# A change to a kernel

A Trainium2 kernel in Tile for eight cores. Each change is traced through the code before it is run; then its result is given, and at the end why.

## The inputs

From the reference program:

~~~python
kernel_name = 'mk_flamingo_gated_d1_seqx_r4_51d8a4'
~~~

The reference program's inputs, by name, type and shape, before any split over the cores:

~~~text
x: bfloat16 [16, 256, 256]
ctx_1024: bfloat16 [16, 256, 256]
g_xattn: bfloat16 [1]
g_ffn: bfloat16 [1]
L0_xattn_Wq: bfloat16 [256, 256]
L0_xattn_bq: bfloat16 [256]
L0_xattn_Wk: bfloat16 [256, 256]
L0_xattn_bk: bfloat16 [256]
L0_xattn_Wv: bfloat16 [256, 256]
L0_xattn_bv: bfloat16 [256]
L0_ffn_router_kernel_DE: bfloat16 [256, 8]
L0_ffn_kernel_gating_EDF: bfloat16 [8, 256, 512]
L0_ffn_kernel_up_EDF: bfloat16 [8, 256, 512]
L0_ffn_kernel_down_EFD: bfloat16 [8, 512, 256]
~~~

## The kernel

This version passes the check below.

~~~python
import concourse.bass as bass
import concourse.tile as tile
from concourse import mybir
F32 = mybir.dt.float32
BF16 = mybir.dt.bfloat16
AF = mybir.ActivationFunctionType
OP = mybir.AluOpType
AX = mybir.AxisListType
PSUM = bass.MemoryType.PSUM
P = 128
D = 256
H = 16
HD = 16
E = 8
F = 512
C = 128
EPS = 1e-5
def input_shard_spec():
    ax = ("core_a", "core_b", "hbm")
    return {"x": (ax, None, None), "ctx_1024": (ax, None, None)}
def kernel(tc, ins, outs):
    nc = tc.nc
    x, ctx = ins["x"], ins["ctx_1024"]
    out = outs[0]
    from contextlib import ExitStack
    I32 = mybir.dt.int32
    U32 = mybir.dt.uint32
    F16 = mybir.dt.float16
    ET = mybir.EngineType
    with ExitStack() as st:
        const = st.enter_context(tc.tile_pool(name="const", bufs=1))
        wpool = st.enter_context(tc.tile_pool(name="wpool", bufs=1))
        act = st.enter_context(tc.tile_pool(name="act", bufs=1))
        work = st.enter_context(tc.tile_pool(name="work", bufs=2))
        ps_m = st.enter_context(tc.tile_pool(name="ps_m", bufs=2, space=PSUM))
        ps_x = tc.tile_pool(name="ps_x", bufs=1, space=PSUM)
        ps_xp = ps_x.__enter__()
        def ctile(pool, shape, dt, name):
            return pool.tile(shape, dt, name=name, tag=name)
        def wtile(shape, dt, name, bufs=2):
            return work.tile(shape, dt, name=name, tag=name, bufs=bufs)
        def psum_m(shape, dt):
            return ps_m.tile(shape, dt, name="pm", tag="m")
        xbank = [ps_xp.tile([P, 512], F32, name=f"xb{i}", tag=f"xb{i}") for i in range(6)]
        xt = ctile(act, [P, 2, 2, D], BF16, "xt")
        ct = ctile(act, [P, 2, 2, D], BF16, "ct")
        brow = ctile(const, [2, H, 32], BF16, "brow")
        gt = ctile(const, [P, 2], BF16, "gt")
        bvb = ctile(const, [P, D], BF16, "bvb")
        wr = ctile(const, [P, 2, E], BF16, "wr")
        w_in = {n: ctile(wpool, [P, 2, D], BF16, "raw" + n) for n in ("Wk", "Wq", "Wv")}
        wqp = ctile(wpool, [P, 2, H, 32], BF16, "wqp")
        wkp = ctile(wpool, [P, 2, H, 32], BF16, "wkp")
        wvT = ctile(wpool, [P, 2, D], BF16, "wvT")
        ident = ctile(const, [P, P], BF16, "ident")
        mhalf = ctile(const, [P, 2], F32, "mhalf")
        va = ctile(act, [P, 2, 2, H, HD + 1], BF16, "va")
        tg = ctile(const, [P, 2], F32, "tg")
        dume = ctile(const, [P, 1], F32, "dume")
        warm = ctile(const, [P, 512], BF16, "warm")
        bqk = ctile(const, [P, 4, 2], F32, "bqk")
        cT = ctile(act, [P, 2, 4, P], BF16, "cT")
        xnT = ctile(act, [P, 2, 4, P], BF16, "xnT")
        qT = ctile(act, [P, 2, 4, 2 * P], BF16, "qT")
        kT = ctile(act, [P, 2, 4, 2 * P], BF16, "kT")
        x1 = ctile(act, [P, 2, 2, D], F32, "x1")
        mine = ctile(act, [P, 2, 2, D], BF16, "mine")
        xb = ctile(act, [P, 2, 2, D], F32, "xb")
        tbv = ctile(const, [P, D], F32, "tbv")
        identf = ctile(const, [P, P], F32, "identf")
        onesf = ctile(const, [P, P], F32, "onesf")
        tri = ctile(const, [P, P], BF16, "tri")
        ones = ctile(const, [P, P], BF16, "ones")
        iotac = ctile(const, [P, C], BF16, "iotac")
        iota8 = ctile(const, [P, E], F32, "iota8")
        wrc = ctile(const, [P, 2, E], F32, "wrc")
        wrf = ctile(const, [P, 2, E], F32, "wrf")
        V, A, T, G = nc.vector, nc.scalar, nc.tensor, nc.gpsimd
        MS = tc.manual_schedule(engines={ET.PE, ET.Activation, ET.DVE, ET.Pool, ET.SP})
        MS.__enter__()
        def ldw(eng, n):
            eng.dma_start(out=w_in[n][:], in_=ins["L0_xattn_" + n].rearrange("(k p) d -> p k d", p=P))
        def ldx(b):
            nc.sync.dma_start(out=xt[:, b], in_=x[b].rearrange("(p j) d -> p j d", j=2))
        def ldc(b):
            nc.sync.dma_start(out=ct[:, b], in_=ctx[b].rearrange("(p j) d -> p j d", j=2))
        V.memset(warm[:], 1.0)
        V.memset(brow[:], 0.0)
        V.memset(wkp[:], 0.0)
        V.memset(wqp[:], 0.0)
        V.memset(dume[:], 0.0)
        ldx(0)
        ldw(A, "Wk")
        ldc(0)
        ldw(A, "Wq")
        G.memset(ident[:], 0.0)
        G.affine_select(out=ident[:], in_=ident[:], compare_op=OP.not_equal, fill=1.0, base=0,
                        pattern=[[-1, P]], channel_multiplier=1)
        G.memset(mhalf[:], -0.5)
        nc.sync.dma_start(out=brow[0:1, :, 0:HD], in_=ins["L0_xattn_bq"].rearrange("(o h i) -> o h i", o=1, h=H))
        nc.sync.dma_start(out=brow[1:2, :, 0:HD], in_=ins["L0_xattn_bk"].rearrange("(o h i) -> o h i", o=1, h=H))
        A.activation(dume[:], dume[:], AF.Exp)
        ldw(nc.sync, "Wv")
        nc.sync.dma_start(out=gt[:, 0:1], in_=ins["g_xattn"][:].partition_broadcast(P))
        ldx(1)
        ldc(1)
        nc.sync.dma_start(out=bvb[:], in_=ins["L0_xattn_bv"][:].partition_broadcast(P))
        nc.sync.dma_start(out=wr[:], in_=ins["L0_ffn_router_kernel_DE"].rearrange("(k p) e -> p k e", p=P))
        nc.sync.dma_start(out=gt[:, 1:2], in_=ins["g_ffn"][:].partition_broadcast(P))
        wg, wu, wd = [], [], []
        for e in range(E):
            g_ = ctile(wpool, [P, 2, F], BF16, f"wg{e}")
            u_ = ctile(wpool, [P, 2, F], BF16, f"wu{e}")
            d_ = ctile(wpool, [P, 4, D], BF16, f"wd{e}")
            nc.sync.dma_start(out=g_[:], in_=ins["L0_ffn_kernel_gating_EDF"][e].rearrange("(k p) f -> p k f", p=P))
            nc.sync.dma_start(out=u_[:], in_=ins["L0_ffn_kernel_up_EDF"][e].rearrange("(k p) f -> p k f", p=P))
            nc.sync.dma_start(out=d_[:], in_=ins["L0_ffn_kernel_down_EFD"][e].rearrange("(k p) d -> p k d", p=P))
            wg.append(g_)
            wu.append(u_)
            wd.append(d_)
        def vcopy(out, in_):
            V.tensor_copy(out=out, in_=in_)
        def acopy(out, in_):
            A.copy(out=out, in_=in_)
        def ln_stats(srcs, tagp):
            n = len(srcs)
            mv = wtile([P, n, 2], F32, "mv" + tagp)
            bs = wtile([P, n, 6], F32, "bs" + tagp)
            for i, s in enumerate(srcs):
                V.bn_stats(out=bs[:, i], in_=s)
            for i, s in enumerate(srcs):
                V.bn_aggr(out=mv[:, i, :], in_=bs[:, i])
            ve = wtile([P, n], F32, "ve" + tagp)
            V.tensor_scalar(out=ve[:], in0=mv[:, :, 1], scalar1=EPS, scalar2=None, op0=OP.add)
            rs = wtile([P, n], F32, "rs" + tagp)
            G.tensor_tensor(out=rs[:], in0=ve[:], in1=mhalf[:, 0:n], op=OP.pow)
            return mv, rs
        def ln_apply(dst, srcs, mv, rs):
            for j, s in enumerate(srcs):
                V.tensor_scalar(out=dst[:, j], in0=s, scalar1=mv[:, j, 0:1], scalar2=rs[:, j:j + 1],
                                op0=OP.subtract, op1=OP.mult)
        def w_transposes(n, dst, ev):
            pt = psum_m([P, 2, D], BF16)
            for dk in range(2):
                for ek in range(2):
                    T.transpose(out=pt[:, dk, ek * P:(ek + 1) * P], in_=w_in[n][:, ek, dk * P:(dk + 1) * P],
                                identity=ident[:])
            if n == "Wv":
                ev(out=dst[:], in_=pt[:])
            else:
                ev(out=dst[:, :, :, 0:HD], in_=pt[:].rearrange("p k (h i) -> p k h i", h=H))
        def xpose(src, b, dst, ev):
            pt = psum_m([P, 2, 2, P], BF16)
            for j in range(2):
                for dk in range(2):
                    T.transpose(out=pt[:, dk, j], in_=src[:, j, dk * P:(dk + 1) * P], identity=ident[:])
            ev(out=dst[:, :, 2 * b:2 * b + 2], in_=pt[:])
        def proj(b, dst, wp, src, bi, alloc, g0, ng, engs):
            pp = alloc([P, ng, 2 * P], F32)
            for gg in range(ng):
                g = g0 + gg
                for dk in range(2):
                    T.matmul(pp[:, gg], lhsT=wp[:, dk, 4 * g:4 * g + 4].rearrange("p h i -> p (h i)"),
                             rhs=src[:, dk, 2 * b:2 * b + 2].rearrange("p j t -> p (j t)"),
                             start=(dk == 0), stop=(dk == 1))
            for gg in range(ng):
                g = g0 + gg
                if engs[gg] == "v":
                    V.tensor_scalar(out=dst[:, b, g], in0=pp[:, gg], scalar1=bqk[:, g, bi:bi + 1],
                                    scalar2=None, op0=OP.add)
                else:
                    A.activation(dst[:, b, g], pp[:, gg], AF.Identity, bias=bqk[:, g, bi:bi + 1])
        def vproj(b):
            pv = psum_m([P, 2, D], F32)
            for j in range(2):
                for dk in range(2):
                    T.matmul(pv[:, j], lhsT=cT[:, dk, 2 * b + j], rhs=wvT[:, dk], start=(dk == 0), stop=(dk == 1))
            V.tensor_scalar(out=va[:, b, :, :, 0:HD], in0=pv[:].rearrange("p j (h i) -> p j h i", h=H),
                            scalar1=tg[:, 0:1], scalar2=None, op0=OP.mult)
        for i in range(5):
            T.matmul(xbank[4][:], lhsT=warm[:, 0:P], rhs=warm[:], start=True, stop=True)
        def xtile(i, bf):
            t = xbank[i]
            return lambda shape, dt: t[:].rearrange("p (g t) -> p g t", g=2)
        mv0, rs0 = ln_stats([xt[:, 0, j] for j in range(2)], "1")
        w_transposes("Wk", wkp, vcopy)
        xpose(ct[:, 0], 0, cT, acopy)
        w_transposes("Wq", wqp, acopy)
        pb = psum_m([P, 4, 2], BF16)
        for g in range(4):
            T.transpose(out=pb[:, g, :], in_=brow[:, 4 * g:4 * g + 4, :].rearrange("o h i -> o (h i)"),
                        identity=ident[0:2, 0:2])
        xn0 = wtile([P, 2, D], BF16, "xn")
        ln_apply(xn0, [xt[:, 0, j] for j in range(2)], mv0, rs0)
        vcopy(out=bqk[:], in_=pb[:])
        proj(0, kT, wkp, cT, 1, xtile(2, 0), 0, 2, "aa")
        xpose(xn0, 0, xnT, vcopy)
        proj(0, kT, wkp, cT, 1, xtile(3, 0), 2, 2, "vv")
        proj(0, qT, wqp, xnT, 0, xtile(0, 0), 0, 2, "av")
        proj(0, qT, wqp, xnT, 0, xtile(1, 0), 2, 2, "av")
        ps_x.__exit__(None, None, None)
        ps_o = st.enter_context(tc.tile_pool(name="ps_o", bufs=1, space=PSUM, reuse_waits="tile"))
        ps_s = tc.tile_pool(name="ps_s", bufs=2, space=PSUM, reuse_waits="tile")
        ps_sp = ps_s.__enter__()
        def psum_s(shape, dt=F32):
            return ps_sp.tile(shape, dt, name="sc", tag="sc")
        def psum_o(shape=(P, 2, 512)):
            return ps_o.tile(list(shape), F32, name="po", tag="po")
        w_transposes("Wv", wvT, vcopy)
        G.memset(va[:, :, :, :, HD:HD + 1], 1.0)
        G.tensor_copy(out=identf[:], in_=ident[:])
        G.memset(onesf[:], 1.0 / D)
        G.memset(tri[:], 1.0)
        G.affine_select(out=tri[:], in_=tri[:], compare_op=OP.is_gt, fill=0.0, base=0,
                        pattern=[[1, P]], channel_multiplier=-1)
        G.affine_select(out=tri[:], in_=tri[:], compare_op=OP.not_equal, fill=512.0, base=0,
                        pattern=[[-1, P]], channel_multiplier=1)
        G.memset(ones[:], 1.0)
        G.iota(iotac[:], pattern=[[1, C]], base=0, channel_multiplier=0, allow_small_or_imprecise_dtypes=True)
        G.iota(iota8[:], pattern=[[1, E]], base=0, channel_multiplier=0, allow_small_or_imprecise_dtypes=True)
        po = {}
        def scores(b, hp):
            g, hh = divmod(hp * 2, 4)
            sc = psum_s([P, 2, 2, 2 * P])
            for kt in range(2):
                for i in range(2):
                    r = 32 * (hh + i)
                    T.matmul(sc[:, i, kt], lhsT=kT[r:r + 32, b, g, kt * P:(kt + 1) * P],
                             rhs=qT[r:r + 32, b, g, :], start=True, stop=True)
            pr = wtile([P, 2, 2, 2 * P], BF16, "pr", 3)
            A.activation(pr[:], sc[:], AF.Exp, scale=0.25)
            return pr
        def av(b, hp, pr):
            if hp == 0:
                po[b] = psum_o()
            pov = po[b][:, :, 0:H * (HD + 1)].rearrange("p j (h i) -> p j h i", h=H)
            for i in range(2):
                h = hp * 2 + i
                for j in range(2):
                    for kt in range(2):
                        T.matmul(pov[:, j, h], lhsT=pr[:, i, kt, j * P:(j + 1) * P], rhs=va[:, b, kt, h],
                                 start=(kt == 0), stop=(kt == 1))
        def attn_out(b):
            pov = po[b][:, :, 0:H * (HD + 1)].rearrange("p j (h i) -> p j h i", h=H)
            rl = wtile([P, 2, H], F32, "rl")
            V.reciprocal(out=rl[:], in_=pov[:, :, :, HD])
            at = wtile([P, 2, H, HD], F32, "at")
            V.tensor_tensor(out=at[:], in0=pov[:, :, :, 0:HD],
                            in1=rl[:].unsqueeze(3).to_broadcast([P, 2, H, HD]), op=OP.mult)
            V.tensor_tensor(out=x1[:, b], in0=at[:].rearrange("p j h i -> p j (h i)"), in1=xb[:, b], op=OP.add)
        def route_steps(b, big):
            R = {}
            def s0():
                ptf = psum_m([P, 2, 2, P], F32)
                for j in range(2):
                    for dk in range(2):
                        T.transpose(out=ptf[:, dk, j], in_=x1[:, b, j, dk * P:(dk + 1) * P], identity=identf[:])
                x1T = wtile([P, 2, 2, P], F32, "x1T")
                big(out=x1T[:], in_=ptf[:])
                R["x1T"] = x1T
                R["mv"], R["rs"] = ln_stats([x1[:, b, j] for j in range(2)], "2")
            def s1():
                pl = psum_m([P, 2, E], F32)
                for j in range(2):
                    for dk in range(2):
                        T.matmul(pl[:, j], lhsT=R["x1T"][:, dk, j], rhs=wrc[:, dk], start=(dk == 0), stop=(dk == 1))
                lg = wtile([P, 2, E], F32, "lg")
                vcopy(out=lg[:], in_=pl[:])
                mx = wtile([P, 2, 8], F32, "mx")
                ix = wtile([P, 2, 8], U32, "ix")
                for j in range(2):
                    V.max(out=mx[:, j], in_=lg[:, j])
                for j in range(2):
                    V.max_index(out=ix[:, j], in_max=mx[:, j], in_values=lg[:, j])
                ixf = wtile([P, 2, 2], F32, "ixf")
                vcopy(out=ixf[:], in_=ix[:, :, 0:2])
                E12 = wtile([P, 2, 2, E], F32, "E12")
                V.tensor_tensor(out=E12[:].rearrange("p j k e -> p (j k) e"),
                                in0=iota8[:].unsqueeze(1).to_broadcast([P, 4, E]),
                                in1=ixf[:].rearrange("p j k -> p (j k)").unsqueeze(2).to_broadcast([P, 4, E]),
                                op=OP.is_equal)
                m2 = wtile([P, 2, E], BF16, "m2")
                V.tensor_tensor(out=m2[:], in0=E12[:, :, 0], in1=E12[:, :, 1], op=OP.add)
                hi = wtile([P, 2, D], BF16, "hi")
                ln_apply(hi, [x1[:, b, j] for j in range(2)], R["mv"], R["rs"])
                zz = wtile([P, 2, 8], F32, "zz")
                G.tensor_tensor(out=zz[:], in0=mx[:], in1=mx[:, :, 0:1].to_broadcast([P, 2, 8]), op=OP.subtract)
                G.tensor_tensor(out=zz[:], in0=zz[:], in1=R["rs"][:].unsqueeze(2).to_broadcast([P, 2, 8]), op=OP.mult)
                R.update(m2=m2, E12=E12, hi=hi, zz=zz)
            def s2():
                m2 = R["m2"]
                pp = psum_m([P, 3, E], F32)
                T.matmul(pp[:, 0], lhsT=tri[:], rhs=m2[:, 0], start=True, stop=True)
                T.matmul(pp[:, 1], lhsT=ones[:], rhs=m2[:, 0], start=True, stop=False)
                T.matmul(pp[:, 1], lhsT=tri[:], rhs=m2[:, 1], start=False, stop=True)
                for j in range(2):
                    T.matmul(pp[:, 2], lhsT=ones[:], rhs=m2[:, j], start=(j == 0), stop=(j == 1))
                pos = wtile([P, 3, E], F32, "pos")
                V.tensor_scalar(out=pos[:], in0=pp[:], scalar1=-512.0, scalar2=None, op0=OP.add)
                nn = wtile([1, E], I32, "nn")
                V.tensor_scalar(out=nn[:], in0=pos[0:1, 2], scalar1=512.0, scalar2=None, op0=OP.add)
                S = wtile([P, 2, E, C], BF16, "S")
                for e in range(E):
                    for j in range(2):
                        V.tensor_scalar(out=S[:, j, e], in0=iotac[:], scalar1=pos[:, j, e:e + 1], scalar2=None,
                                        op0=OP.is_equal)
                R.update(pos=pos, nn=nn, S=S)
            def s3():
                tz = wtile([P, 2, 8], F32, "tz")
                A.activation(tz[:], R["zz"][:], AF.Tanh, scale=0.5)
                dn = wtile([P, 2, 8], F32, "dn")
                V.tensor_scalar(out=dn[:], in0=tz[:], scalar1=-1.0, scalar2=1.0, op0=OP.mult, op1=OP.add)
                V.reciprocal(out=dn[:], in_=dn[:])
                es = wtile([P, 2, 8], F32, "es")
                V.scalar_tensor_tensor(out=es[:], in0=tz[:], scalar=1.0, in1=dn[:], op0=OP.add, op1=OP.mult)
                p1 = wtile([P, 2], F32, "p1")
                V.tensor_reduce(out=p1[:], in_=es[:], axis=AX.X, op=OP.add)
                V.reciprocal(out=p1[:], in_=p1[:])
                dd = wtile([P, 2], F32, "dd")
                V.scalar_tensor_tensor(out=dd[:], in0=es[:, :, 1], scalar=-1.0, in1=p1[:], op0=OP.add, op1=OP.mult)
                R["dd"] = dd
            def s4():
                th = wtile([P, 2], F32, "th")
                A.activation(th[:], R["dd"][:], AF.Tanh, scale=-0.5)
                w12 = wtile([P, 2, 2], F32, "w12")
                G.tensor_scalar(out=w12[:, :, 0], in0=th[:], scalar1=0.5, scalar2=0.5, op0=OP.mult, op1=OP.add)
                G.tensor_scalar(out=w12[:, :, 1], in0=th[:], scalar1=-0.5, scalar2=0.5, op0=OP.mult, op1=OP.add)
                wa = wtile([P, 2, 2, E], F32, "wa")
                G.tensor_tensor(out=wa[:].rearrange("p j k e -> p (j k) e"),
                                in0=R["E12"][:].rearrange("p j k e -> p (j k) e"),
                                in1=w12[:].rearrange("p j k -> p (j k)").unsqueeze(2).to_broadcast([P, 4, E]),
                                op=OP.mult)
                wt = wtile([P, 2, E], BF16, "wt")
                G.tensor_tensor(out=wt[:], in0=wa[:, :, 0], in1=wa[:, :, 1], op=OP.add)
                R["wt"] = wt
            return R, [s0, s1, s2, s3, s4]
        def gather(R, eg, evs):
            if eg == 0:
                R["xg"] = wtile([P, 2, E, C], BF16, "xg")
            for m in range(2):
                pg = psum_m([P, 4, C], F32)
                for j in range(2):
                    T.matmul(pg[:].rearrange("p e c -> p (e c)"), lhsT=R["hi"][:, j, m * P:(m + 1) * P],
                             rhs=R["S"][:, j, 4 * eg:4 * eg + 4].rearrange("p e c -> p (e c)"),
                             start=(j == 0), stop=(j == 1))
                evs[m](out=R["xg"][:, m, 4 * eg:4 * eg + 4], in_=pg[:])
        def slot_weights(R):
            pw = psum_m([P, E], F32)
            for e in range(E):
                for j in range(2):
                    T.matmul(pw[:, e:e + 1], lhsT=R["S"][:, j, e], rhs=R["wt"][:, j, e:e + 1],
                             start=(j == 0), stop=(j == 1))
            R["wsl"] = wtile([P, E], F32, "wsl")
            vcopy(out=R["wsl"][:], in_=pw[:])
        def scat_t(R, eg, ev):
            if eg == 0:
                R["ST"] = wtile([P, E, 2, P], BF16, "ST")
            pt = psum_m([P, 4, 2, P], BF16)
            for ei in range(4):
                for j in range(2):
                    T.transpose(out=pt[:, ei, j], in_=R["S"][:, j, 4 * eg + ei], identity=ident[:])
            ev(out=R["ST"][:, 4 * eg:4 * eg + 4], in_=pt[:])
        def ffn_in(R, e):
            pgu = [psum_f([P, 4, C], "fg"), psum_f([P, 4, C], "fu")]
            for gu, w in ((0, wg), (1, wu)):
                for f in range(4):
                    for dk in range(2):
                        T.matmul(pgu[gu][:, f], lhsT=w[e][:, dk, f * P:(f + 1) * P], rhs=R["xg"][:, dk, e],
                                 start=(dk == 0), stop=(dk == 1))
            sg = wtile([P, 4, C], BF16, "sg", 3)
            A.activation(sg[:], pgu[0][:], AF.Silu)
            hT = wtile([P, 4, C], BF16, "hT", 3)
            V.tensor_tensor(out=hT[:], in0=pgu[1][:], in1=sg[:], op=OP.mult)
            return hT
        def ffn_out(R, e, hT):
            if e == 0:
                R["ys"] = wtile([P, E, D], BF16, "ys")
            py = psum_m([P, D], F32)
            for f in range(4):
                T.matmul(py[:], lhsT=hT[:, f], rhs=wd[e][:, f], start=(f == 0), stop=(f == 3))
            A.activation(R["ys"][:, e], py[:], AF.Copy, scale=R["wsl"][:, e:e + 1])
        def scatter(R, e):
            if e == 0:
                R["pf"] = psum_o()
            for j in range(2):
                T.matmul(R["pf"][:, j, 0:D], lhsT=R["ST"][:, e, j], rhs=R["ys"][:, e], start=(e == 0), stop=(e == E - 1))
        def finish(b, R):
            for j in range(2):
                V.scalar_tensor_tensor(out=mine[:, b, j], in0=R["pf"][:, j, 0:D], scalar=tg[:, 1:2], in1=x1[:, b, j],
                                       op0=OP.mult, op1=OP.add)
        mv1 = {}
        def b1_ln():
            mv1["s"] = ln_stats([xt[:, 1, j] for j in range(2)], "1")
        def b1_xn():
            mv1["xn"] = wtile([P, 2, D], BF16, "xn")
            ln_apply(mv1["xn"], [xt[:, 1, j] for j in range(2)], *mv1["s"])
        def xb_prep():
            G.tensor_scalar(out=tbv[:], in0=bvb[:], scalar1=tg[:, 0:1], scalar2=None, op0=OP.mult)
            for b in range(2):
                for j in range(2):
                    G.tensor_tensor(out=xb[:, b, j], in0=xt[:, b, j], in1=tbv[:], op=OP.add)
            G.tensor_copy(out=wrf[:], in_=wr[:])
        def router_centre():
            pwm = psum_m([P, E], F32)
            for dk in range(2):
                T.matmul(pwm[:], lhsT=onesf[:], rhs=wrf[:, dk], start=(dk == 0), stop=(dk == 1))
            V.tensor_tensor(out=wrc[:], in0=wrf[:], in1=pwm[:].unsqueeze(1).to_broadcast([P, 2, E]), op=OP.subtract)
        R0, r0 = route_steps(0, vcopy)
        R1, r1 = route_steps(1, acopy)
        def tanh0():
            A.activation(tg[:, 0:1], gt[:, 0:1], AF.Tanh)
        fill = {
            0: [tanh0, lambda: vproj(0), b1_ln],
            1: [xb_prep, lambda: xpose(ct[:, 1], 1, cT, vcopy)],
            2: [b1_xn, lambda: proj(1, kT, wkp, cT, 1, psum_m, 0, 2, "vv")],
            3: [lambda: xpose(mv1["xn"], 1, xnT, vcopy)],
            4: [lambda: proj(1, kT, wkp, cT, 1, psum_m, 2, 2, "vv")],
            5: [lambda: proj(1, qT, wqp, xnT, 0, psum_m, 0, 2, "vv")],
            6: [lambda: proj(1, qT, wqp, xnT, 0, psum_m, 2, 2, "vv"), lambda: vproj(1)],
            7: [lambda: attn_out(0)],
            8: [router_centre],
            9: [],
            10: [r0[0]],
            11: [],
            12: [r0[1]],
            13: [],
            14: [r0[2]],
            15: [r0[3]],
        }
        prs = {}
        N = 16
        prs[0] = scores(0, 0)
        for p in range(N):
            if p + 1 < N:
                prs[p + 1] = scores((p + 1) // 8, (p + 1) % 8)
            if p == 0:
                for f in fill[0]:
                    f()
            av(p // 8, p % 8, prs.pop(p))
            if p > 0:
                for f in fill[p]:
                    f()
        ps_s.__exit__(None, None, None)
        ps_f = st.enter_context(tc.tile_pool(name="ps_f", bufs=2, space=PSUM, reuse_waits="tile"))
        def psum_f(shape, tag):
            return ps_f.tile(shape, F32, name=tag, tag=tag)
        r0[4]()
        A.activation(tg[:, 1:2], gt[:, 1:2], AF.Tanh)
        gather(R0, 0, (vcopy, acopy))
        attn_out(1)
        gather(R0, 1, (vcopy, acopy))
        r1[0]()
        slot_weights(R0)
        def moe(b, R, fill):
            hs = {}
            for s in range(E + 2):
                if s < E:
                    hs[s] = ffn_in(R, s)
                for f in fill.get(s, ()):
                    f()
                if 0 <= s - 1 < E:
                    ffn_out(R, s - 1, hs.pop(s - 1))
                if 0 <= s - 2 < E:
                    scatter(R, s - 2)
            finish(b, R)
        moe(0, R0, {
            0: [lambda: scat_t(R0, 0, vcopy)],
            1: [r1[1], lambda: scat_t(R0, 1, acopy)],
            2: [],
            3: [r1[2]],
            4: [r1[3]],
            5: [r1[4]],
            6: [lambda: gather(R1, 0, (vcopy, acopy))],
            7: [lambda: gather(R1, 1, (vcopy, acopy)), lambda: slot_weights(R1)],
        })
        moe(1, R1, {
            0: [lambda: scat_t(R1, 0, vcopy)],
            1: [lambda: scat_t(R1, 1, acopy)],
        })
        MS.__exit__(None, None, None)
        every = ctile(act, [P, 8, 1024], BF16, "every")
        with tc.collective(replica_groups=[list(range(8))], shared_outs=[every[:]], sems=1) as cc:
            (recv,) = cc.sems
            cc.remote_dma_broadcast_einops(every[:], mine[:].rearrange("p b j d -> p (b j d)"), remote_sem=recv,
                                           repeat="R p f -> S p R f")
            cc.wait_inc(recv, 16, acquire=[every[:]])
        ov = out.rearrange("(r b) (p j) d -> b p r (j d)", b=2, j=2)
        for b in range(2):
            nc.sync.dma_start(out=ov[b], in_=every[:].rearrange("p r (b f) -> b p r f", b=2)[b])
~~~

## The check

Each version is built for the chip and then run in the instruction-level simulator with its race detector on. The run must end, and the outputs must be finite and agree with the reference within bounds. A version can fail by a data race, a semaphore race, a deadlock, NaN or inf, wrong values, a read of memory that it has not written, or a refusal by the build. The simulator fills memory that was never written with NaN and refuses most reads of bytes that still belong to an earlier tile. Tile gives a tile its slot at its first write; tiles of one tag take their slots in the order in which the code first writes them, while other ready work may be reordered; a deadlock over slots is found when the kernel is built.

## Change 1, to the kernel above

~~~diff
--- before.py
+++ after.py
@@ -198,6 +198,7 @@
         proj(0, kT, wkp, cT, 1, xtile(3, 0), 2, 2, "vv")
         proj(0, qT, wqp, xnT, 0, xtile(0, 0), 0, 2, "av")
         proj(0, qT, wqp, xnT, 0, xtile(1, 0), 2, 2, "av")
+        A.activation(tg[:, 0:1], gt[:, 0:1], AF.Tanh)
         ps_x.__exit__(None, None, None)
         ps_o = st.enter_context(tc.tile_pool(name="ps_o", bufs=1, space=PSUM, reuse_waits="tile"))
         ps_s = tc.tile_pool(name="ps_s", bufs=2, space=PSUM, reuse_waits="tile")
@@ -227,7 +228,7 @@
                     r = 32 * (hh + i)
                     T.matmul(sc[:, i, kt], lhsT=kT[r:r + 32, b, g, kt * P:(kt + 1) * P],
                              rhs=qT[r:r + 32, b, g, :], start=True, stop=True)
-            pr = wtile([P, 2, 2, 2 * P], BF16, "pr", 3)
+            pr = wtile([P, 2, 2, 2 * P], BF16, "pr", 4)
             A.activation(pr[:], sc[:], AF.Exp, scale=0.25)
             return pr
         def av(b, hp, pr):
@@ -298,7 +299,7 @@
                 pos = wtile([P, 3, E], F32, "pos")
                 V.tensor_scalar(out=pos[:], in0=pp[:], scalar1=-512.0, scalar2=None, op0=OP.add)
                 nn = wtile([1, E], I32, "nn")
-                V.tensor_scalar(out=nn[:], in0=pos[0:1, 2], scalar1=512.0, scalar2=None, op0=OP.add)
+                V.tensor_scalar(out=nn[:], in0=pp[0:1, 2], scalar1=1.0, scalar2=float(C), op0=OP.max, op1=OP.min)
                 S = wtile([P, 2, E, C], BF16, "S")
                 for e in range(E):
                     for j in range(2):
@@ -360,13 +361,23 @@
                 for j in range(2):
                     T.transpose(out=pt[:, ei, j], in_=R["S"][:, j, 4 * eg + ei], identity=ident[:])
             ev(out=R["ST"][:, 4 * eg:4 * eg + 4], in_=pt[:])
-        def ffn_in(R, e):
+        def load_counts(b, R):
+            _, regs = nc.values_load_multi_w_load_instructions(
+                R["nn"][0:1, 0:E], engines=[ET.PE], min_val=1, max_val=C,
+                skip_runtime_bounds_check_because="clamped to [1, C] where it is computed")
+            sh = [T.shape_register(8 * b + e) for e in range(E)]
+            for q in range(2):
+                T.move_shape(sh[4 * q:4 * q + 4], [[(1, regs[4 * q + i])] for i in range(4)])
+            R["sh"] = sh
+        def ffn_in(R, e, dyn=True):
             pgu = [psum_f([P, 4, C], "fg"), psum_f([P, 4, C], "fu")]
             for gu, w in ((0, wg), (1, wu)):
                 for f in range(4):
                     for dk in range(2):
-                        T.matmul(pgu[gu][:, f], lhsT=w[e][:, dk, f * P:(f + 1) * P], rhs=R["xg"][:, dk, e],
-                                 start=(dk == 0), stop=(dk == 1))
+                        o, r = pgu[gu][:, f], R["xg"][:, dk, e]
+                        if dyn:
+                            o, r = o.shape_from_register(R["sh"][e]), r.shape_from_register(R["sh"][e])
+                        T.matmul(o, lhsT=w[e][:, dk, f * P:(f + 1) * P], rhs=r, start=(dk == 0), stop=(dk == 1))
             sg = wtile([P, 4, C], BF16, "sg", 3)
             A.activation(sg[:], pgu[0][:], AF.Silu)
             hT = wtile([P, 4, C], BF16, "hT", 3)
@@ -407,25 +418,28 @@
             V.tensor_tensor(out=wrc[:], in0=wrf[:], in1=pwm[:].unsqueeze(1).to_broadcast([P, 2, E]), op=OP.subtract)
         R0, r0 = route_steps(0, vcopy)
         R1, r1 = route_steps(1, acopy)
-        def tanh0():
-            A.activation(tg[:, 0:1], gt[:, 0:1], AF.Tanh)
+        def dummy(n=512):
+            pd = psum_m([P, 512], F32)
+            T.matmul(pd[:, 0:n], lhsT=warm[:, 0:P], rhs=warm[:, 0:n], start=True, stop=True)
+        def p1(dst, wp, src, bi, g0):
+            return lambda: proj(1, dst, wp, src, bi, psum_m, g0, 1, "v")
         fill = {
-            0: [tanh0, lambda: vproj(0), b1_ln],
-            1: [xb_prep, lambda: xpose(ct[:, 1], 1, cT, vcopy)],
-            2: [b1_xn, lambda: proj(1, kT, wkp, cT, 1, psum_m, 0, 2, "vv")],
-            3: [lambda: xpose(mv1["xn"], 1, xnT, vcopy)],
-            4: [lambda: proj(1, kT, wkp, cT, 1, psum_m, 2, 2, "vv")],
-            5: [lambda: proj(1, qT, wqp, xnT, 0, psum_m, 0, 2, "vv")],
-            6: [lambda: proj(1, qT, wqp, xnT, 0, psum_m, 2, 2, "vv"), lambda: vproj(1)],
-            7: [lambda: attn_out(0)],
-            8: [router_centre],
-            9: [],
-            10: [r0[0]],
-            11: [],
-            12: [r0[1]],
-            13: [],
-            14: [r0[2]],
-            15: [r0[3]],
+            0: [lambda: w_transposes("Wv", wvT, vcopy), b1_ln],
+            1: [lambda: vproj(0), lambda: xpose(ct[:, 1], 1, cT, vcopy)],
+            2: [b1_xn, xb_prep, p1(kT, wkp, cT, 1, 0), p1(kT, wkp, cT, 1, 1)],
+            3: [lambda: xpose(mv1["xn"], 1, xnT, vcopy), p1(kT, wkp, cT, 1, 2)],
+            4: [p1(kT, wkp, cT, 1, 3), p1(qT, wqp, xnT, 0, 0)],
+            5: [p1(qT, wqp, xnT, 0, 1), p1(qT, wqp, xnT, 0, 2)],
+            6: [p1(qT, wqp, xnT, 0, 3), lambda: vproj(1)],
+            7: [dummy, router_centre],
+            8: [lambda: attn_out(0), dummy],
+            9: [dummy, dummy],
+            10: [dummy],
+            11: [r0[0], dummy],
+            12: [r0[1], dummy],
+            13: [dummy],
+            14: [r0[2], dummy],
+            15: [r0[3], dummy],
         }
         prs = {}
         N = 16
@@ -433,13 +447,12 @@
         for p in range(N):
             if p + 1 < N:
                 prs[p + 1] = scores((p + 1) // 8, (p + 1) % 8)
-            if p == 0:
-                for f in fill[0]:
-                    f()
+            if p > 1:
+                av((p - 2) // 8, (p - 2) % 8, prs.pop(p - 2))
+            for f in fill[p]:
+                f()
+        for p in (N - 2, N - 1):
             av(p // 8, p % 8, prs.pop(p))
-            if p > 0:
-                for f in fill[p]:
-                    f()
         ps_s.__exit__(None, None, None)
         ps_f = st.enter_context(tc.tile_pool(name="ps_f", bufs=2, space=PSUM, reuse_waits="tile"))
         def psum_f(shape, tag):
@@ -455,7 +468,7 @@
             hs = {}
             for s in range(E + 2):
                 if s < E:
-                    hs[s] = ffn_in(R, s)
+                    hs[s] = ffn_in(R, s, not (b == 0 and s < 2))
                 for f in fill.get(s, ()):
                     f()
                 if 0 <= s - 1 < E:
@@ -463,6 +476,7 @@
                 if 0 <= s - 2 < E:
                     scatter(R, s - 2)
             finish(b, R)
+        load_counts(0, R0)
         moe(0, R0, {
             0: [lambda: scat_t(R0, 0, vcopy)],
             1: [r1[1], lambda: scat_t(R0, 1, acopy)],
@@ -473,6 +487,7 @@
             6: [lambda: gather(R1, 0, (vcopy, acopy))],
             7: [lambda: gather(R1, 1, (vcopy, acopy)), lambda: slot_weights(R1)],
         })
+        load_counts(1, R1)
         moe(1, R1, {
             0: [lambda: scat_t(R1, 0, vcopy)],
             1: [lambda: scat_t(R1, 1, acopy)],
~~~

### Trace

1. Hunks in order.
   - (a) A Tanh into `tg[:, 0:1]` on ScalarE, placed before `ps_x` closes.
   - (b) Tag `pr` goes from 3 to 4 buffers.
   - (c) `nn` is computed from PSUM `pp[0:1, 2]` with max 1 and min C, instead of from `pos`.
   - (d) `load_counts` adds PE registers and shape registers 8*b + e. `ffn_in` gains `dyn`, which gives the gate and up matmuls a register-held column count.
   - (e) `tanh0` is removed. `dummy` (tag `m`) and `p1` are new, and the `fill` table is rearranged.
   - (f) The main loop now runs `av` two trips behind, followed by a tail loop for N-2 and N-1.
   - (g) `moe` passes `dyn` as false for b == 0 and s < 2.
   - (h) `load_counts` is called before each `moe`.

2. Hunk (a). Is `gt[:, 0:1]` written before the Tanh reads it? The line `nc.sync.dma_start(out=gt[:, 0:1], ...)` comes earlier in the code, so the read depends on that DMA. The readers of `tg[:, 0:1]` are `vproj` and `xb_prep`, both traced later. The operands are a [P, 1] BF16 input and an F32 output in SBUF, legal for ScalarE. Closed.

3. Hunk (b). Which `pr` tiles are live at once? At trip p, `scores` makes tile p+1 while p-2, p-1 and p still wait for `av`. That is four live tiles against four buffers. At p = 2, tile 3 takes the fourth slot and `av(0, 0)` then frees tile 0. At p = 3, tile 4 takes that slot. At p = 14, tile 15 is made with 12, 13 and 14 live. No cycle arises. The growth is 1024 BF16 elements, 2 KiB per partition, which is small.

4. Hunk (c). VectorE reads one PSUM input and writes an SBUF I32 tile [1, E]. `pp[:, 2]` is filled by the two `ones` matmuls before it. The value is a token count, at least 0, clamped to 1..128. Legal and written.

5. Hunk (e), `fill[0]` and `fill[1]`. `w_transposes("Wv", wvT, vcopy)` now runs a second time, since the line after `psum_o` is still there. It writes the same values to `wvT`. `vproj(0)` in `fill[1]` reads `wvT`, `cT` for batch 0 and `tg`, all written by then. The ones column of `va` comes from `G.memset(va[:, :, :, :, HD:HD + 1], 1.0)`. The first `av` comes at p = 2, before `fill[2]` but after `fill[1]`. Nothing is missing here.

6. Projections of batch 1.
   - `cT` for batch 1 is written in `fill[1]`. Keys g = 0 and 1 come in `fill[2]`, g = 2 in `fill[3]` and g = 3 in `fill[4]`.
   - `xnT` comes in `fill[3]`. Queries g = 0 come in `fill[4]`, g = 1 and 2 in `fill[5]` and g = 3 in `fill[6]`.
   - The first reader is `scores(1, 0)`, issued at p = 7. All groups exist by then.
   - `vproj(1)` is in `fill[6]`, and `av(1, 0)` is at p = 10. `router_centre` in `fill[7]` reads `wrf`, written by `xb_prep` in `fill[2]`.
   
   These orders hold.

7. Hunk (f) against `fill[8]`. Which `av` calls come before `attn_out(0)`? The loop says `if p > 1: av((p - 2) // 8, (p - 2) % 8, prs.pop(p - 2))` and then runs `fill[p]`.
   - At p = 2 it runs `av(0, 0)`, which makes `po[0]`.
   - At p = 7 it runs `av(0, 5)`.
   - At p = 8 it runs `av(0, 6)`, heads 12 and 13, and then `fill[8]`, whose first entry is `attn_out(0)`.
   - At p = 9 it runs `av(0, 7)`, heads 14 and 15.
   
   So `attn_out(0)` is traced before `av(0, 7)`.

8. What does `attn_out(0)` read? `V.reciprocal(out=rl[:], in_=pov[:, :, :, HD])` takes all H = 16 heads. The multiply then takes `pov[:, :, :, 0:HD]`, again all heads. Each head holds 17 columns, so heads 14 and 15 are columns 238 to 271 of each of the two banks of `po[0]`. No matmul has written those columns of this tile: `av(0, 0)` to `av(0, 6)` cover columns 0 to 237.

9. Could ordering by Tile rescue the read? Dependencies follow the traced order, so the later matmuls of `av(0, 7)` wait for the VectorE reads, not the reverse. `manual_schedule` covers PE and DVE, and no edge puts the write before the read. The read therefore precedes the write on every schedule, and no race arises because the pair is ordered.

10. What lies in those bytes? The pool `ps_o` opens after `ps_x` exits. With `ps_m` at 2 banks, `po` at 2 and `sc` at 2 x 2, all eight banks are in use, so `po` lies in banks that `xbank` tiles held. Those columns were last written through an `xbank` tile, or never written at all. The printed code does not fix which bank. In either case the reciprocal reads bytes that `po[0]` never wrote, which the check refuses.

11. Batch 1 for comparison. The tail loop runs `av(1, 6)` and `av(1, 7)` after trip 15, and `attn_out(1)` comes after the loop. `po[1]` is taken at p = 10 with one buffer, after the last traced use of `po[0]` in `av(0, 7)` at p = 9. No slot cycle shows.

12. `dummy` tiles. Each is one bank of tag `m` with two buffers, written and never read. `warm` is memset at the start. The [P, 512] F32 output is exactly one bank of 2 KiB. Legal.

13. Hunks (d), (g) and (h). `nn` is written in `r0[2]`, before `load_counts(0, R0)`. For batch 1, `r1[2]` runs at s = 3 of the first `moe`. Shape registers 0 to 7 and 8 to 15 do not overlap. The two full trips, s = 0 and 1, fill both buffers of `fg` and `fu`.

14. From s = 2 a matmul covers only n columns of each 128, yet `A.activation(sg[:], pgu[0][:], AF.Silu)` reads all of them. With n below 128, the remaining columns hold an earlier tile's values. Whether the simulator counts them as written by a matmul with a register shape is not printed, and the Trainium skill does not say. This is a second possible failure of the same kind, met later.

15. Weighing. The read in steps 7 to 10 is certain and comes in the attention loop, before any expert matmul. The columns of step 14 are only possible and come later. Had the bytes been admitted, they would have given NaN or wrong attention output for heads 14 and 15, but refusal of the read comes first. The forecast is a read of PSUM that this tile has not written.

Verdict before the run: it reads memory that it has not written, or goes out of bounds (chance of passing: 4 in 100).

### Result

The version read memory that it had not written, or went out of bounds.

~~~text
concourse.bass_interp.WorkerFailure: Worker process crashed during simulation: 1 (exit code 1), 2 (exit code 1), 3 (exit code 1), 4 (exit code 1), 5 (exit code 1), 6 (exit code 1), 7 (exit code 1), 8 (exit code 1)
Worker 1 raised RuntimeError: Attempt to read data for psum tensor po_380 (id: 19) accessed memory that's potentially conflicting with
- xb0_112 (line 44, id: 1)
- xb1_113 (line 44, id: 2)
(The other workers
~~~

## Why change 1 failed

Another version passed the same check. Against the failing version:

~~~diff
--- before.py
+++ after.py
@@ -370,7 +370,7 @@
                 T.move_shape(sh[4 * q:4 * q + 4], [[(1, regs[4 * q + i])] for i in range(4)])
             R["sh"] = sh
         def ffn_in(R, e, dyn=True):
-            pgu = [psum_f([P, 4, C], "fg"), psum_f([P, 4, C], "fu")]
+            pgu = fbank[e % 2]
             for gu, w in ((0, wg), (1, wu)):
                 for f in range(4):
                     for dk in range(2):
@@ -432,8 +432,8 @@
             5: [p1(qT, wqp, xnT, 0, 1), p1(qT, wqp, xnT, 0, 2)],
             6: [p1(qT, wqp, xnT, 0, 3), lambda: vproj(1)],
             7: [dummy, router_centre],
-            8: [lambda: attn_out(0), dummy],
-            9: [dummy, dummy],
+            8: [dummy, dummy],
+            9: [lambda: attn_out(0), dummy, dummy],
             10: [dummy],
             11: [r0[0], dummy],
             12: [r0[1], dummy],
@@ -454,9 +454,8 @@
         for p in (N - 2, N - 1):
             av(p // 8, p % 8, prs.pop(p))
         ps_s.__exit__(None, None, None)
-        ps_f = st.enter_context(tc.tile_pool(name="ps_f", bufs=2, space=PSUM, reuse_waits="tile"))
-        def psum_f(shape, tag):
-            return ps_f.tile(shape, F32, name=tag, tag=tag)
+        ps_f = st.enter_context(tc.tile_pool(name="ps_f", bufs=1, space=PSUM, reuse_waits="tile"))
+        fbank = [[ps_f.tile([P, 4, C], F32, name=f"f{i}{k}", tag=f"f{i}{k}") for k in range(2)] for i in range(2)]
         r0[4]()
         A.activation(tg[:, 1:2], gt[:, 1:2], AF.Tanh)
         gather(R0, 0, (vcopy, acopy))
~~~

The cause is the new `fill` entry `8: [lambda: attn_out(0), dummy]` set against an `av` call that now runs two trips late. Trip 8 issues `av(0, 6)` and then `attn_out(0)`; `av(0, 7)` comes only at trip 9. `V.reciprocal(out=rl[:], in_=pov[:, :, :, HD])` reads all 16 heads, yet heads 14 and 15 (columns 238 to 271 of each 512-column half of `po`) have no matmul yet. Those bytes still belong to the `xbank` tiles of the closed pool, so the read of `po_380` is refused as conflicting with `xb0_112` and `xb1_113`. The message names the tile but not the reader. In the printed code only `attn_out` and `finish` read `po` tiles, and every such read but this `attn_out(0)` comes after matmuls that wrote all its columns, so this is the reader.

The deciding rule is the stated check: most reads of bytes that still belong to an earlier tile are refused, this one among them. Tile orders accesses as traced, so the late write cannot help.

The passing kernel ran `av(p // 8, p % 8, prs.pop(p))` at trip 7, ahead of `attn_out(0)`. The repair moves `attn_out(0)` to trip 9, after `av(0, 7)`. This is a cure. The repair also replaces the rotating `fg` and `fu` tiles by fixed `fbank` tiles; that change does not touch the `po` tile which the message names.

The result on a chip would be wrong (not run): nothing there refuses the read, so heads 14 and 15 of batch 0 would be normalised from leftover PSUM data.

The trace in hindsight. The trace reached the real cause; step 7 decided it, with 8 to 10 supplying the columns and the old owner. Recounted: 14 x 17 = 238, last column 271; banks 2 + 2 + 4 = 8. The message settles the doubt of step 10: the banks are those of `xb0` and `xb1`. Step 14 rested on simulator behaviour that is not printed. The run stopped before it, so this result does not settle it for the failing version. The passing version still has matmuls narrowed by register and a Silu over all columns, and it passed, but its `fbank` tiles are kept for all experts and were written in full at s = 0 and 1 of the first `moe`, whereas the failing version takes new `fg` and `fu` tiles for each expert. Its pass therefore does not clear the doubt of step 14 about the failing version.

To carry over. When a software pipeline delays a producer by some trips, recount for each consumer in the fill table the trip in which the last producer call it reads is now issued; here `attn_out(0)` needed `av(0, 7)`, which moved to trip 9.
